# A change to a kernel

A Trainium2 kernel in raw Bass. Each change is traced through the code before it is run; then its result is given, and at the end why.

## The inputs

The reference program's inputs, by name, type and shape:

~~~text
x: float32 [8, 128, 128]
cond_1024: float32 [8, 128]
ctx_1024: float32 [8, 120, 128]
L0_xcond_w_ada: float32 [128, 1152]
L0_xcond_b_ada: float32 [1152]
L0_xcond_w_qkv: float32 [128, 384]
L0_xcond_b_qkv: float32 [384]
L0_xcond_w_so: float32 [128, 128]
L0_xcond_b_so: float32 [128]
L0_xcond_w_q: float32 [128, 128]
L0_xcond_b_q: float32 [128]
L0_xcond_w_kv: float32 [128, 256]
L0_xcond_b_kv: float32 [256]
L0_xcond_w_co: float32 [128, 128]
L0_xcond_b_co: float32 [128]
L0_xcond_w_m1: float32 [128, 1024]
L0_xcond_b_m1: float32 [1024]
L0_xcond_w_m2: float32 [512, 128]
L0_xcond_b_m2: float32 [128]
L1_xcond_W_mod: float32 [128, 768]
L1_xcond_b_mod: float32 [768]
L1_xcond_W_qkv: float32 [128, 384]
L1_xcond_b_qkv: float32 [384]
L1_xcond_W_proj: float32 [128, 128]
L1_xcond_b_proj: float32 [128]
L1_xcond_W_qc: float32 [128, 128]
L1_xcond_b_qc: float32 [128]
L1_xcond_W_kvc: float32 [128, 256]
L1_xcond_b_kvc: float32 [256]
L1_xcond_W_cproj: float32 [128, 128]
L1_xcond_b_cproj: float32 [128]
L1_xcond_W_mlp1: float32 [128, 512]
L1_xcond_b_mlp1: float32 [512]
L1_xcond_W_mlp2: float32 [512, 128]
L1_xcond_b_mlp2: float32 [128]
L2_xcond_Wq: float32 [128, 128]
L2_xcond_bq: float32 [128]
L2_xcond_Wkv: float32 [128, 256]
L2_xcond_bkv: float32 [256]
L2_xcond_Wp: float32 [128, 128]
L2_xcond_bp: float32 [128]
L2_xcond_Wss_q: float32 [128, 256]
L2_xcond_bss_q: float32 [256]
L2_xcond_Wss_kv: float32 [128, 256]
L2_xcond_bss_kv: float32 [256]
L3_xcond_ln1_w: float32 [256, 128]
L3_xcond_ln1_b: float32 [256]
L3_xcond_ln2_w: float32 [256, 128]
L3_xcond_ln2_b: float32 [256]
L3_xcond_ln3_w: float32 [256, 128]
L3_xcond_ln3_b: float32 [256]
L3_xcond_qkv_w: float32 [384, 128]
L3_xcond_sa_out_w: float32 [128, 128]
L3_xcond_q_w: float32 [128, 128]
L3_xcond_k_w: float32 [128, 128]
L3_xcond_v_w: float32 [128, 128]
L3_xcond_ca_out_w: float32 [128, 128]
L3_xcond_ffn_w1: float32 [512, 128]
L3_xcond_ffn_b1: float32 [512]
L3_xcond_ffn_w2: float32 [128, 512]
L3_xcond_ffn_b2: float32 [128]
~~~

## The kernel

This version passes the check below. Parts that the changes do not touch are left out, as marked.

~~~python
from contextlib import ExitStack
import numpy as np
import concourse.bass as bass
from concourse import mybir
F32 = mybir.dt.float32
BF16 = mybir.dt.bfloat16
ALU = mybir.AluOpType
ACT = mybir.ActivationFunctionType
AX = mybir.AxisListType.X
B, L, C, LC = 8, 128, 128, 120
H = 16
D = C // H
G = 4
J = H // G
SHIFT = 32
HID = 512
CH = HID // C
SCALE = float(D) ** -0.5
S = H // 2
R = 2 * D
PARTS = 3
Q_SLOTS = [(0, 3, 2), (0, 2, 1)]
K_SLOTS = [(0, 1, 3), (1, 1, 3), (2, 1, 2)]
TAKEN = -3.0e38
MODS = ["L0a", "L0c", "L0m", "L1a", "L1m", "L2q", "L2kv", "L31", "L32", "L33"]
# ... lines 26 to 31 stand in the diff
        self.ctx, self.rope, self.bias, self.gate, self.act = ctx, rope, bias, gate, act
        self.attn = kind != "mlp"
        self.keys = LC if ctx is not None else L
BLOCKS = [
    Blk("soft", "sa0", mod=0, windows=2, gate=0),
    Blk("topk", "xa0", mod=1, ctx=0, gate=1),
    Blk("mlp", "ml0", mod=2, gate=2, act=ACT.Silu),
    Blk("soft", "sa1", mod=3, gate=3),
    Blk("soft", "xa1", ctx=1),
    Blk("mlp", "ml1", mod=4, gate=4, act=ACT.Gelu_apprx_tanh),
    Blk("soft", "xa2", mod=5, eps=1e-5, ctx=2),
    Blk("soft", "sa3", mod=7, eps=1e-5, rope=True, bias=False),
    Blk("soft", "xa3", mod=8, eps=1e-5, ctx=0, rope=True, bias=False),
# ... lines 45 to 50 stand in the diff
for _k in BLOCKS:
    for _w, _n in ((("q", C), ("k", C), ("qr", C * _k.rope), ("kr", C * _k.rope), ("v", C), ("o", C)) if _k.attn
                   else (("w1", HID * (2 if _k.act == ACT.Silu else 1)), ("w2", HID))):
        if _n:
            WCOL[_k.name, _w] = _at
            _at += _n
WTOT = _at
WSPLIT = [WCOL["xa0", "q"], WCOL["ml0", "w1"], WCOL["sa1", "q"], WCOL["xa2", "q"], WTOT]
# ... lines 59 to 68 left out
CTOT = 642
def build(nc, x, cond_t, ctx_n, ctx_t, wmod, bmod, wts, bias, consts, out, scratch):
    with ExitStack() as ctx:
        def sb(name, shape, dt=F32):
            return ctx.enter_context(nc.sbuf_tensor(name, shape, dt))
        def sem(name):
            return ctx.enter_context(nc.semaphore(name))
        def sems(name, n=G):
            return [sem(f"{name}{i}") for i in range(n)]
        bank_a = [ctx.enter_context(nc.psum_tensor(f"bank_a{i}", [128, 512], F32)) for i in range(2)]
        bank_b = [ctx.enter_context(nc.psum_tensor(f"bank_b{i}", [128, 512], F32)) for i in range(2)]
        bank_o = ctx.enter_context(nc.psum_tensor("bank_o", [128, 512], F32))
        bank_p = ctx.enter_context(nc.psum_tensor("bank_p", [128, 512], F32))
        bank_f = ctx.enter_context(nc.psum_tensor("bank_f", [128, 512], F32))
        bank_m = ctx.enter_context(nc.psum_tensor("bank_m", [128, 512], F32))
# ... lines 84 to 86 left out
        c_sb = sb("c_sb", [128, CTOT])
        wmod_sb = sb("wmod_sb", [128, NVEC * C])
        bmod_sb = sb("bmod_sb", [128, NVEC])
        cond_sb = sb("cond_sb", [128, B])
        scond_sb = sb("scond_sb", [128, B])
        mods = sb("mods", [128, NVEC * B])
        bprime = sb("bprime", [128, NBLK])
        gbias = sb("gbias", [128, GATED * B])
        ctxn_sb = sb("ctxn_sb", [LC, B * C])
        ctx_sb = [sb(f"ctx_sb{i}", [128, B * LC]) for i in range(3)]
        cstat = sb("cstat", [LC, B * 6])
        cmv = sb("cmv", [LC, B * 2])
        ceps = sb("ceps", [LC, 2 * B])
        crstd = sb("crstd", [LC, 2 * B])
        cnorm = sb("cnorm", [LC, 2 * B * C])
# ... lines 102 to 114 left out
        qk = [sb(f"qk{i}", [128, 2 * L]) for i in range(2)]
        ropec = sb("ropec", [128, 2 * L])
        ropes = sb("ropes", [128, 2 * L])
# ... lines 118 to 131 left out
        on = sb("on", [128, C])
        ont = sb("ont", [128, L])
        yt = sb("yt", [128, L])
        top = sb("top", [128, H * 16])
        nbias = sb("nbias", [128, H])
        s3 = sb("s3", [128, H * LC])
        ex = sb("ex", [128, H * LC])
# ... lines 139 to 145 stand in the diff
        gb_made = sem("gb_made")
        c_stat, c_aggr, c_eps, c_rstd, c_norm, c_tr, c_out = (
            sem("c_stat"), sem("c_aggr"), sem("c_eps"), sem("c_rstd"), sem("c_norm"), sem("c_tr"), sem("c_out"))
        st_done, aggr_done, eps_done, rstd_done, xn_done = (
            sem("st_done"), sem("aggr_done"), sem("eps_done"), sem("rstd_done"), sem("xn_done"))
        xnt_done, ht_done, qkp_done, proj_done = sem("xnt_done"), sem("ht_done"), sem("qkp_done"), sem("proj_done")
        ph_done, pr_done, pm_done, parts_done = sem("ph_done"), sem("pr_done"), sem("pm_done"), sem("parts_done")
        parts_out, q_in, k_in = sems("parts_out", 2), sems("q_in", 2), sems("k_in", 2)
        ctx_copied, ropec_done, ropes_done = sem("ctx_copied"), sem("ropec_done"), sem("ropes_done")
        qk_done, v_done, qbd_done = sem("qk_done"), sem("v_done"), sem("qbd_done")
        a_done, a_free = sems("a_done"), sems("a_free")
        m1_done, r1_done, m2_done, mparts_done = sem("m1_done"), sem("r1_done"), sem("m2_done"), sem("mparts_done")
        mpt_done, mt_done = sem("mpt_done"), sem("mt_done")
        t8_done, tmr_done, t16_done, s3_done, mask_done, p_done = (
            sems("t8_done"), sems("tmr_done"), sems("t16_done"), sems("s3_done"), sems("mask_done"), sems("p_done"))
        b_done, pt_done, pv_done = sems("b_done"), sems("pt_done"), sems("pv_done", G - 1)
        o_done, o_free = sem("o_done"), sem("o_free")
        otn_done, rec_done, on_done, ont_done, ontc_done = (
            sem("otn_done"), sem("rec_done"), sem("on_done"), sem("ont_done"), sem("ontc_done"))
        y_done, yt_done, yb_done, xadd_done = sem("y_done"), sem("yt_done"), sem("yb_done"), sem("xadd_done")
        act_done, hid_done = sem("act_done"), sem("hid_done")
        stored = sem("stored")
# ... lines 168 to 173 left out
        def attn_(n):
            return before(n, "soft", "topk")
        def soft_(n):
            return before(n, "soft")
        def topk_(n):
            return before(n, "topk")
# ... lines 180 to 183 left out
        def rope_(n):
            return B * sum(k.rope for k in BLOCKS[:n])
        class At:
# ... lines 187 to 201 left out
            def wait(self, semaphore, base, back=0, carry=None):
                count = self.count(base, back)
                if carry and self.i is not None:
                    self.eng.wait_ge(*carry)
                self.wait_count(semaphore, count)
            def count(self, base, back=0):
                return self.value(1, base + 1 - back)
            def wait_count(self, semaphore, count):
                if self.i is not None or count > 0:
                    self.eng.wait_ge(semaphore, count)
            def wait_dma(self, semaphores, base, dmas, back=0):
                self.wait_count(semaphores[self.u], self.count_dma(base, dmas, back))
            def count_dma(self, base, dmas, back=0):
                unit = 16 * dmas
                return self.value(unit // 2, unit * (base // 2 + 1 - back // 2) - unit // 2 * self.u)
# ... lines 217 to 233 stand in the diff
                        step(*(At(eng, n, c + d, i, held) for d in near))
                for c in (5, 6, 7):
                    step(*(fixed(n, c + d) for d in near))
            step(fixed(NBLK, -1), None, None, None, None)
        def w(k, what, n=C, at=0):
            c = WCOL[k.name, what] + at
            return w_sb[:, c:c + n]
        def bcol(k, what, at=0):
            c = BCOL[k.name, what] + at
# ... lines 243 to 248 left out
            return t[:].rearrange("f (q t) -> f q t", q=2)
        block = ctx.enter_context(nc.Block())
        @block.sync
        def _(sp):
            sp.dma_start(cond_sb[:], cond_t).then_inc(small_in, 16)
# ... lines 254 to 260 stand in the diff
            for s, hi in zip(w_in[1:], WSPLIT[1:]):
                lo = WSPLIT[w_in.index(s) - 1]
                sp.dma_start(w_sb[:, lo:hi], wts[:, lo:hi]).then_inc(s, 16)
            part_of = [scratch[u].rearrange("q p f t -> f (q p) t") for u in range(2)]
            def parts_to_slots(a):
                if not a.k.attn:
                    return
                u, base = a.u, attn_(a.n)
                made, used = a.count(base), a.count(base, 2)
                out = a.count_dma(base, 1)
                q_read, k_read = a.count_dma(base, len(Q_SLOTS), 2), a.count_dma(base, len(K_SLOTS), 2)
                a.wait_count(parts_done, made)
                a.wait_count(q_in[u], q_read)
                a.wait_count(k_in[u], k_read)
                sp.dma_start(part_of[u], parts[u][:].rearrange("f (qp t) -> f qp t", t=L)).then_inc(parts_out[u], 16)
                a.wait_count(parts_out[u], out)
                for i, (tensor, slots, sem_in) in enumerate(((qst[u], Q_SLOTS, q_in[u]), (kst[u], K_SLOTS, k_in[u]))):
                    a.wait_count((qbd_done, b_done[G - 1])[i], used)
                    at = 0
                    for first, n, times in slots:
                        src = scratch[u][i, first:first + n].rearrange("p (r s) t -> (p r) (s t)", s=S)
                        if times > 1:
                            src = src[None].broadcast_to([times, n * R, S * L])
                        sp.dma_start(tensor[at:at + n * times * R, :], src).then_inc(sem_in, 16)
                        at += n * times * R
            pipeline(sp, lambda done, now, nxt, aft, far: parts_to_slots(aft) if aft is not None else None)
            for b in range(B):
                sp.wait_ge(xadd_done, xadd_(NBLK - 1) + b + 1)
                sp.dma_start(out[b, SHIFT:L, :], x_sb[0:L - SHIFT, b * C:(b + 1) * C]).then_inc(stored, 16)
                sp.dma_start(out[b, 0:SHIFT, :], x_sb[L - SHIFT:L, b * C:(b + 1) * C]).then_inc(stored, 16)
            sp.wait_ge(stored, 2 * 16 * B)
        @block.gpsimd
        def _(pool):
# ... lines 294 to 305 left out
            for wd in range(2):
                for j in range(J):
                    for t in vwin[wd]:
                        last = nc.gpsimd.memset(
                            t[64 * wd:64 * wd + 64, :].rearrange("p (g r) -> p g r", g=G)[:, :, 64 * j + 32 + j:64 * j + 33 + j], 1.0)
            last.then_inc(pads_made, 1)
            pool.wait_ge(pads_made, 1)
            def context():
                pool.wait_ge(c_aggr, 1)
                var = cmv[:].rearrange("p (b t) -> p b t", t=2)[:, :, 1]
                for e, eps in enumerate((1e-6, 1e-5)):
                    last = nc.gpsimd.tensor_scalar(ceps[:, e * B:(e + 1) * B], var, eps, None, ALU.add)
# ... lines 318 to 323 stand in the diff
                a.wait(xn_done, all_(a.n), 2, carry=(pads_made, 1))
                nc.gpsimd.tensor_scalar(vareps[:, u:u + 1], mv[:, 2 * u + 1:2 * u + 2], a.k.eps, None, ALU.add).then_inc(eps_done, 1)
                a.wait(eps_done, all_(a.n))
                nc.gpsimd.tensor_tensor(rstd[:, u:u + 1], vareps[:, u:u + 1], half_neg[:, 0:1], ALU.pow).then_inc(rstd_done, 1)
            def context_of(a):
                if a.k.ctx is None:
                    return
                if a.k.ctx and a.first:
                    pool.wait_ge(c_out, 10)
                if a.k.ctx == 0 and a.first:
# ... lines 334 to 347 stand in the diff
                u = a.u
                a.wait(pm_done, attn_(a.n))
                nc.gpsimd.tensor_tensor(part(parts[u], 2), both(pres[u]), part(parts[u], 1), ALU.subtract).then_inc(parts_done, 1)
            def keep_top(a):
                if a.k.kind != "topk":
                    return
                for g in range(G):
                    cols = slice(g * J * LC, (g + 1) * J * LC)
                    a.wait(s3_done[g], topk_(a.n), carry=(pads_made, 1))
                    nc.gpsimd.tensor_scalar(s3[:, cols], s3[:, cols], TAKEN, None, ALU.is_le).then_inc(mask_done[g], 1)
                    a.wait(mask_done[g], topk_(a.n))
                    a.wait(a_free[g], attn_(a.n))
                    a.wait(b_done[g], attn_(a.n), 1)
                    nc.gpsimd.tensor_tensor(pn[:, cols], ex[:, cols], s3[:, cols], ALU.mult).then_inc(p_done[g], 1)
            def step(done, now, nxt, aft, far):
# ... lines 363 to 369 stand in the diff
                if nxt is not None:
                    keep_top(nxt)
            pipeline(pool, step, context)
        @block.scalar
        def _(sc):
            sc.dma_start(x_sb[0:L - SHIFT, :].rearrange("p (b c) -> p b c", b=B), x[:, SHIFT:L, :].rearrange("b t c -> t b c")).then_inc(x_in, 16)
            sc.dma_start(x_sb[L - SHIFT:L, :].rearrange("p (b c) -> p b c", b=B), x[:, 0:SHIFT, :].rearrange("b t c -> t b c")).then_inc(x_in, 16)
            sc.dma_start(w_sb[:, 0:WSPLIT[0]], wts[:, 0:WSPLIT[0]]).then_inc(w_in[0], 16)
            sc.wait_ge(small_in, 64)
            nc.scalar.activation(scond_sb[:], cond_sb[:], ACT.Silu).then_inc(silu_c, 1)
            sc.wait_ge(mods_made, 1)
            sc.preload_act_table(ACT.Exp)
# ... lines 382 to 394 stand in the diff
                a.wait(xnt_done, all_(a.n))
                a.wait(proj_done, all_(a.n), 2)
                if a.k.mod is None:
                    nc.scalar.activation(ht[a.u][:], bank_p[:, 0:L], ACT.Copy).then_inc(ht_done, 1)
                else:
                    nc.scalar.activation(ht[a.u][:], bank_p[:, 0:L], ACT.Identity, bias=mods[:, a.one((NMOD + a.k.mod) * B)],
                                         scale=mods[:, a.one(a.k.mod * B)]).then_inc(ht_done, 1)
            def qk_out(a):
                if not a.k.attn or a.k.rope:
                    return
                u, n, k = a.u, a.k.keys, a.k
                a.wait(qkp_done, attn_(a.n))
                a.wait(parts_done, attn_(a.n), 2)
                if a.first and a.n == 0:
                    sc.wait_ge(pads_made, 1)
                nc.scalar.activation(qk[u][:, 0:L], bank_p[:, 0:L], ACT.Identity, bias=bcol(k, "q"))
                nc.scalar.activation(qk[u][:, L:L + n], bank_p[:, L:L + n], ACT.Identity, bias=bcol(k, "k")).then_inc(qk_done, 1)
            def high_part(a):
                if not a.k.attn:
                    return
                u, base = a.u, attn_(a.n)
                a.wait(qk_done, base)
                a.wait_dma(parts_out, base, 1, 2)
                nc.scalar.activation(part(parts[u], 0), both(qk[u]), ACT.Copy).then_inc(ph_done, 1)
            def v_out(a):
# ... lines 420 to 424 left out
                for wd in range(k.windows):
                    rows = slice(64 * wd, 64 * wd + 64) if k.windows == 2 else slice(0, n)
# ... lines 427 to 431 left out
                last.then_inc(v_done, 1)
            def maxima_out(a):
                if a.k.kind != "soft":
                    return
                a.wait(mpt_done, soft_(a.n))
                a.wait(b_done[G - 1], attn_(a.n), 1)
                nc.scalar.activation(mt[0:3 * H, :], bank_m[0:3 * H, 0:L // 2].bitcast(BF16), ACT.Copy).then_inc(mt_done, 1)
            def weights_out(a, g):
                a.wait(b_done[g], attn_(a.n))
                if g == 1:
                    a.wait(o_done, all_(a.n), 1)
                else:
                    a.wait(pv_done[g - 2 if g else 2], attn_(a.n), 0 if g else 1)
                if a.k.kind == "soft":
                    n, q = (128, 64) if a.k.windows == 2 else (a.k.keys, L)
# ... lines 447 to 463 stand in the diff
                u, k = a.u, a.k
                a.wait(proj_done, all_(a.n))
                a.wait(o_done, all_(a.n), 2)
                for c in range(CH):
                    last = nc.scalar.activation(act[u][:, c * L:(c + 1) * L], bank_b[u][:, c * L:(c + 1) * L], k.act, bias=bcol(k, "b1", c))
                last.then_inc(act_done, 1)
            def gated(a, dst, src):
                k = a.k
                if k.gate is not None:
                    return nc.scalar.activation(dst, src, ACT.Identity, bias=gbias[:, a.one(k.gate * B)],
                                                scale=mods[:, a.one((2 * NMOD + k.gate) * B)])
# ... lines 475 to 477 left out
            def result_out(a):
                a.wait(o_done, all_(a.n))
                if a.k.attn:
                    a.wait(otn_done, attn_(a.n), 1)
                    nc.scalar.activation(ot[:], bank_o[:, 0:2 * L], ACT.Copy).then_inc(o_free, 1)
                else:
                    a.wait(yb_done, all_(a.n), 1)
                    gated(a, yt[:], bank_o[:, 0:L]).then_inc(o_free, 1)
            def heads_out(a):
                if not a.k.attn:
                    return
                a.wait(ont_done, attn_(a.n))
                nc.scalar.activation(ont[:], bank_f[:, 0:L], ACT.Copy).then_inc(ontc_done, 1)
            def branch_out(a):
                if not a.k.attn:
                    return
                a.wait(y_done, attn_(a.n))
                gated(a, yt[:], bank_f[:, 0:L]).then_inc(yt_done, 1)
            def step(done, now, nxt, aft, far):
                attn = now is not None and now.k.attn
                if aft is not None:
                    modulate(aft)
                if aft is not None:
                    qk_out(aft)
                if attn:
# ... lines 503 to 558 stand in the diff
                    a.wait(xadd_done, xadd_(a.n - 1))
                a.wait(rstd_done, all_(a.n), 2)
                nc.vector.bn_stats(stat[:, 6 * u:6 * u + 6], x_sb[:, a.span(C)]).then_inc(st_done, 1)
                a.wait(st_done, all_(a.n), carry=(x_in, 32))
                nc.vector.bn_aggr(mv[:, 2 * u:2 * u + 2], stat[:, 6 * u:6 * u + 6]).then_inc(aggr_done, 1)
            def normalise(a):
# ... lines 565 to 567 left out
                nc.vector.tensor_scalar(xn[u][:], x_sb[:, a.span(C)], mv[:, 2 * u:2 * u + 1], rstd[:, u:u + 1],
                                        ALU.subtract, ALU.mult).then_inc(xn_done, 1)
            def rotate(a):
                if not (a.k.attn and a.k.rope):
                    return
                u, n, base = a.u, a.k.keys, rope_(a.n)
                parts = [(0, L, "cos", "sin")]
                parts.append((L, n, "cosc", "sinc") if a.k.ctx is not None else (L, n, "cos", "sin"))
                a.wait(qkp_done, attn_(a.n))
                a.wait(qk_done, attn_(a.n), 1)
                for at, m, c, s in parts:
                    last = nc.vector.tensor_tensor(ropec[:, at:at + m], bank_p[:, at:at + m], c_sb[:, CCOL[c]:CCOL[c] + m], ALU.mult)
                last.then_inc(ropec_done, 1)
# ... lines 581 to 586 stand in the diff
                u, base = a.u, attn_(a.n)
                a.wait(ph_done, base)
                a.wait(parts_done, base, 2)
                nc.vector.tensor_tensor(both(pres[u]), both(qk[u]), part(parts[u], 0), ALU.subtract).then_inc(pr_done, 1)
                a.wait(pr_done, base)
                nc.vector.tensor_copy(part(parts[u], 1), both(pres[u])).then_inc(pm_done, 1)
            def spread(a):
# ... lines 594 to 596 left out
                a.wait_dma(q_in, attn_(a.n), len(Q_SLOTS))
                a.wait(b_done[G - 1], attn_(a.n), 2)
# ... lines 599 to 601 left out
            def maximum(a, g):
                n = L // a.k.windows if a.k.ctx is None else LC
                a.wait(a_done[g], attn_(a.n))
                a.wait(mparts_done, soft_(a.n), 1)
                nc.vector.tensor_reduce(nmax[:, g * J:(g + 1) * J], heads4(bank_a[g % 2][:, 0:J * n], n), AX, ALU.max,
                                        negate=True).then_inc(a_free[g], 1)
            def split(a):
                base = soft_(a.n)
                for g in range(G):
                    a.wait(a_free[g], attn_(a.n))
                a.wait(mpt_done, base, 1)
                nc.vector.tensor_copy(mparts[:, 0:H], nmax[:]).then_inc(m1_done, 1)
                a.wait(m1_done, base)
                nc.vector.tensor_tensor(mres[:], nmax[:], mparts[:, 0:H], ALU.subtract).then_inc(r1_done, 1)
                a.wait(r1_done, base)
                nc.vector.tensor_copy(mparts[:, H:2 * H], mres[:]).then_inc(m2_done, 1)
                a.wait(m2_done, base)
                nc.vector.tensor_tensor(mparts[:, 2 * H:3 * H], mres[:], mparts[:, H:2 * H], ALU.subtract).then_inc(mparts_done, 1)
            def take_top(a, g):
                base = topk_(a.n)
                heads = range(g * J, (g + 1) * J)
                a.wait(a_done[g], attn_(a.n), carry=(x_in, 32))
                a.wait(p_done[g], base, 1, carry=(x_in, 32))
# ... lines 625 to 627 left out
                a.wait(t8_done[g], base)
# ... lines 629 to 633 left out
                last.then_inc(tmr_done[g], 1)
                a.wait(tmr_done[g], base, carry=(x_in, 32))
# ... lines 636 to 638 left out
                a.wait(t16_done[g], base, carry=(x_in, 32))
# ... lines 640 to 648 left out
            def divide(a):
                if not a.k.attn:
                    return
                a.wait(otn_done, attn_(a.n))
                f = bank_f[:, 0:4 * 64].rearrange("p (g r) -> p g r", g=G)
                nc.vector.reciprocal(rec[:].rearrange("p (g j) -> p g j", g=G), f[:, :, 32:36]).then_inc(rec_done, 1)
                a.wait(rec_done, attn_(a.n))
                nc.vector.tensor_tensor(
                    on[:].rearrange("p (g j d) -> p g j d", g=G, j=J), f[:, :, 0:32].rearrange("p g (j d) -> p g j d", d=D),
                    rec[:].rearrange("p (g j) -> p g j", g=G)[:, :, :, None].broadcast_to([128, G, J, D]), ALU.mult).then_inc(on_done, 1)
            def add(a):
                a.wait(yb_done, all_(a.n))
                nc.vector.tensor_tensor(x_sb[:, a.span(C)], x_sb[:, a.span(C)], bank_f[:, 0:C], ALU.add).then_inc(xadd_done, 1)
# ... lines 662 to 671 left out
            def attention_biases():
                ve.wait_ge(bp_mm, 1)
# ... lines 674 to 679 left out
                ve.wait_ge(bp_made, 1)
                for n, k in enumerate(BLOCKS):
                    if k.gate is not None:
                        gate = mods[:, (2 * NMOD + k.gate) * B:(2 * NMOD + k.gate + 1) * B]
                        last = nc.vector.tensor_scalar(gbias[:, k.gate * B:(k.gate + 1) * B], gate, bprime[:, n:n + 1], None, ALU.mult)
                last.then_inc(gb_made, 1)
            def step(done, now, nxt, aft, far):
                if now is not None and now.first and now.n == 0:
                    attention_biases()
                if far is not None:
                    stats(far)
                if done is not None:
                    divide(done)
                top = nxt is not None and nxt.k.kind == "topk"
# ... lines 694 to 701 stand in the diff
                if far is not None:
                    normalise(far)
                if nxt is not None:
                    if not top:
# ... lines 706 to 744 stand in the diff
                pe.wait_ge(bp_made, 1)
            def transpose_x(a):
                a.wait(xn_done, all_(a.n))
                a.wait(ht_done, all_(a.n), 1)
                if a.first:
                    if a.n and BLOCKS[a.n - 1].attn:
                        pe.wait_ge(qk_done, attn_(a.n))
                elif a.k.attn:
                    a.wait(qk_done, attn_(a.n), 1)
                nc.tensor.transpose(bank_p[:, 0:L], xn[a.u][:], ident).then_inc(xnt_done, 1)
            def project_qk(a):
# ... lines 756 to 761 left out
                src = cslot[u][:, 0:n] if k.ctx is not None else ht[u][:]
                last = nc.tensor.matmul(bank_p[:, 0:L], w(k, "q"), ht[u][:], start=True, stop=True)
                last = nc.tensor.matmul(bank_p[:, L:L + n], w(k, "k"), src, start=True, stop=True)
                if k.rope:
                    nc.tensor.matmul(bank_p[:, 256:256 + L], w(k, "qr"), ht[u][:], start=True, stop=True)
                    last = nc.tensor.matmul(bank_p[:, 384:384 + n], w(k, "kr"), src, start=True, stop=True)
                last.then_inc(qkp_done, 1)
            def project_v(a):
                if not a.k.attn:
                    return
                u, k, n = a.u, a.k, a.k.keys
# ... lines 773 to 778 stand in the diff
                    a.wait(mt_done, soft_(a.n), 1)
                nc.tensor.matmul(bank_m[0:n, 128:256], src, w(k, "v"), start=True, stop=True).then_inc(proj_done, 1)
            def scores_by_row(a, g):
                u, k = a.u, a.k
                nw = k.windows
                n = L // nw if k.ctx is None else LC
                if g == 0:
                    a.wait(qbd_done, attn_(a.n))
                    a.wait_dma(k_in, attn_(a.n), len(K_SLOTS))
                if a.first and g == 0 and a.n and BLOCKS[a.n - 1].act == ACT.Silu:
                    pe.wait_ge(hid_done, mlp_(a.n))
                a.wait(a_free[g - 2], attn_(a.n), 0 if g >= 2 else 1)
                for wd in range(nw):
                    rows = slice(64 * wd, 64 * wd + 64) if nw == 2 else slice(0, L)
                    for j in range(J):
                        s, hj = g * 2 + j // 2, j % 2
                        last = nc.tensor.matmul(
                            bank_a[g % 2][rows, j * n:(j + 1) * n], qbd[u][:, (hj * S + s) * L + rows.start:(hj * S + s) * L + rows.stop],
                            kst[u][:, s * L + wd * n:s * L + wd * n + n], start=True, stop=True)
                last.then_inc(a_done[g], 1)
            def maxima_in(a):
                if a.k.kind != "soft":
                    return
                a.wait(mparts_done, soft_(a.n), carry=(consts_made, 1))
                a.wait(v_done, attn_(a.n), carry=(consts_made, 1))
                nc.tensor.transpose(bank_m[0:3 * H, 0:L // 2].bitcast(BF16), mparts[:], identb[:]).then_inc(mpt_done, 1)
            def scores_by_key(a, g):
                u, k = a.u, a.k
                bank = bank_b[g % 2]
                if a.first and g < 2 and a.n and not BLOCKS[a.n - 1].attn:
                    pe.wait_ge(act_done, mlp_(a.n))
                a.wait(pt_done[g - 2], attn_(a.n), 0 if g >= 2 else 1)
                if k.kind == "topk":
                    a.wait(p_done[g], topk_(a.n))
# ... lines 813 to 819 left out
                for wd in range(nw):
                    for s in (2 * g, 2 * g + 1):
                        queries = qbd[u][:].rearrange("p (j s t) -> p j s t", j=2, s=S)[:, :, s, wd * q:(wd + 1) * q]
                        at = s % 2 * 2 * q
                        nc.tensor.matmul(bank[n * wd:n * wd + n, at:at + 2 * q], kst[u][:, s * L + n * wd:s * L + n * wd + n], queries,
                                         start=s == 2 * g, stop=False, skip_group_check=True)
            def less_maxima(a, g):
# ... lines 827 to 831 left out
                if g == 0:
                    a.wait(mt_done, soft_(a.n), carry=(consts_made, 1))
# ... lines 834 to 839 left out
            def weigh(a, g):
# ... lines 841 to 843 left out
                a.wait(pt_done[g], attn_(a.n))
                if g == 0:
                    a.wait(v_done, attn_(a.n))
                    a.wait(o_free, all_(a.n), 1)
                out_rows = slice(64 * (g % 2), 64 * (g % 2) + 64)
                for wd in range(k.windows):
                    at = g // 2 * L + wd * q
# ... lines 851 to 874 left out
            def branch_back(a):
# ... lines 876 to 880 left out
                nc.tensor.transpose(bank_f[:, 0:C], yt[:], ident).then_inc(yb_done, 1)
            def hidden(a):
# ... lines 883 to 889 left out
                if a.i is None and a.c < 2 and BLOCKS[a.n - 1].attn:
                    pe.wait_ge(pt_done[2 + u], attn_(a.n))
                    pe.wait_ge(a_free[2 + u], attn_(a.n))
# ... lines 893 to 898 left out
            def down(a):
# ... lines 900 to 904 left out
                src = hid[u] if k.act == ACT.Silu else act[u]
# ... lines 906 to 909 left out
            def step(done, now, nxt, aft, far):
                attn = now is not None and now.k.attn
                rows = nxt is not None and nxt.k.attn
                top = rows and nxt.k.kind == "topk"
# ... lines 914 to 945 left out
                if rows and not top:
                    scores_by_row(nxt, 0)
                if attn:
                    weigh(now, 1)
                if done is not None:
                    project_out(done)
                if rows and not top:
                    scores_by_row(nxt, 1)
# ... lines 954 to 977 stand in the diff
    p = np.arange(128)
    c[:, 0:128] = np.eye(128)
    c[p, CCOL["headmask"] + p % R // D] = 1.0
    r = np.arange(3 * H)
    c[r, CCOL["sel"] + r % H] = 1.0
    half = D // 2
    inv = (1.0 / np.float32(10000.0) ** (np.arange(half, dtype=np.float32) / np.float32(half))).astype(np.float32)
    feature = FEATURES % D
    sign = np.where(feature < half, -1.0, 1.0).astype(np.float32)[:, None]
# ... lines 987 to 991 left out
def kernel(**inputs):
    import concourse.bacc as bacc
    from concourse.bass_utils import run_bass_kernel_spmd
    a = {k: np.asarray(v) for k, v in inputs.items()}
    def l0(s): return a["L0_xcond_" + s]
    def l1(s): return a["L1_xcond_" + s]
    def l2(s): return a["L2_xcond_" + s]
    def l3(s): return a["L3_xcond_" + s]
    def cut(m, i): return m[..., i * C:(i + 1) * C]
    ada, mod, l2q, l2k = (l0("w_ada"), l0("b_ada")), (l1("W_mod"), l1("b_mod")), (l2("Wss_q"), l2("bss_q")), (l2("Wss_kv"), l2("bss_kv"))
    l3n = [(l3(f"ln{i}_w").T, l3(f"ln{i}_b")) for i in (1, 2, 3)]
# ... lines 1003 to 1009 stand in the diff
    def cols(v): return list(v.reshape(-1, C))
    def biases(v, n):
        return [u[FEATURES] if i < n else u for i, u in enumerate(cols(v))]
    def spread(m, n, extra=slice(None)):
        return np.concatenate([cut(m, i)[:, extra][:, FEATURES] if i < n else cut(m, i) for i in range(m.shape[1] // C)], axis=1)
# ... lines 1015 to 1049 left out
~~~

## The check

Each version is built for the chip and then run in the instruction-level simulator with its race detector on. The run must end, and the outputs must be finite and agree with the reference within bounds. A version can fail by a data race, a semaphore race, a deadlock, NaN or inf, wrong values, a read of memory that it has not written, or a refusal by the build. The simulator fills memory that was never written with NaN and refuses most reads of bytes that still belong to an earlier tile.

## Change 1, to the kernel above

~~~diff
--- before.py
+++ after.py
@@ -26,6 +26,8 @@
 GATED = 5
 NMOD = len(MODS)
 NVEC = 2 * NMOD + GATED
+FIRST = [0, NMOD, 2 * NMOD]
+VECS = FIRST + [v for v in range(NVEC) if v not in FIRST]
 class Blk:
     def __init__(self, kind, name, mod=None, eps=1e-6, windows=1, ctx=None, rope=False, bias=True, gate=None, act=None):
         self.kind, self.name, self.mod, self.eps, self.windows = kind, name, mod, eps, windows
@@ -45,6 +47,7 @@
     Blk("mlp", "ml3", mod=9, eps=1e-5, act=ACT.Gelu),
 ]
 NBLK = len(BLOCKS)
+FIRST_MLP = [k.attn for k in BLOCKS].index(False)
 BIASED = [n for n, k in enumerate(BLOCKS) if k.bias and k.attn]
 WCOL = {}
 _at = 0
@@ -139,7 +142,7 @@
         pn = sb("pn", [128, H * LC])
         act = [sb(f"act{i}", [128, HID]) for i in range(2)]
         hid = [sb(f"hid{i}", [128, HID]) for i in range(2)]
-        x_in, w_in, small_in, wmod_in, ctx_in = sem("x_in"), sems("w_in", 5), sem("small_in"), sem("wmod_in"), sem("ctx_in")
+        x_in, w_in, small_in, wmod_in, ctx_in = sem("x_in"), sems("w_in", 5), sem("small_in"), sems("wmod_in", 2), sem("ctx_in")
         silu_c, consts_made, pads_zero, pads_made = sem("silu_c"), sem("consts_made"), sem("pads_zero"), sem("pads_made")
         mods_mm, mods_add, mods_made, bp_mm, bp_made = (
             sem("mods_mm"), sem("mods_add"), sem("mods_made"), sem("bp_mm"), sem("bp_made"))
@@ -217,17 +220,19 @@
             @property
             def first(self):
                 return self.i is None and self.c == 0
-        def pipeline(eng, step, context=None):
+        def pipeline(eng, step, early=None, late=None):
             def fixed(n, c):
                 n, c = n + c // B, c % B
                 return At(eng, n, c) if 0 <= n < NBLK else None
             near = (-1, 0, 1, 2, 3)
             for c in (-3, -2, -1):
                 step(*(fixed(0, c + d) for d in near))
-                if c == -2 and context is not None:
-                    context()
+                if c == -2 and early:
+                    early()
             for n in range(NBLK):
                 step(*(fixed(n, d) for d in near))
+                if n == FIRST_MLP and late:
+                    late()
                 with eng.Fori(0, 2) as i:
                     for c in (1, 2):
                         held = {}
@@ -254,7 +259,9 @@
             sp.dma_start(bmod_sb[:], bmod).then_inc(small_in, 16)
             sp.dma_start(b_sb[:], bias).then_inc(small_in, 16)
             sp.dma_start(c_sb[:], consts).then_inc(small_in, 16)
-            sp.dma_start(wmod_sb[:], wmod).then_inc(wmod_in, 16)
+            cut = len(FIRST) * C
+            sp.dma_start(wmod_sb[:, 0:cut], wmod[:, 0:cut]).then_inc(wmod_in[0], 16)
+            sp.dma_start(wmod_sb[:, cut:], wmod[:, cut:]).then_inc(wmod_in[1], 16)
             sp.dma_start(ctx_sb[0][:], ctx_t).then_inc(ctx_in, 16)
             sp.dma_start(ctxn_sb[:].rearrange("p (b c) -> p b c", b=B), ctx_n.rearrange("b s c -> s b c")).then_inc(ctx_in, 16)
             lo = 0
@@ -318,6 +325,13 @@
                 last.then_inc(c_eps, 1)
                 pool.wait_ge(c_eps, 1)
                 nc.gpsimd.tensor_tensor(crstd[:], ceps[:], half_neg[0:LC, :], ALU.pow).then_inc(c_rstd, 1)
+                pool.wait_ge(c_rstd, 1)
+                for e in range(2):
+                    for b in range(B):
+                        last = nc.gpsimd.tensor_scalar(
+                            cnorm[:, (e * B + b) * C:(e * B + b + 1) * C], ctxn_sb[:, b * C:(b + 1) * C], cmv[:, 2 * b:2 * b + 1],
+                            crstd[:, e * B + b:e * B + b + 1], ALU.subtract, ALU.mult)
+                    last.then_inc(c_norm, 1)
             def rstd_of(a):
                 u = a.u
                 a.wait(aggr_done, all_(a.n), carry=(pads_made, 1))
@@ -334,14 +348,6 @@
                     pool.wait_ge(ctx_in, 32)
                 a.wait(proj_done, all_(a.n), 2)
                 nc.gpsimd.tensor_copy(cslot[a.u][:], ctx_sb[a.k.ctx][:, a.span(LC)]).then_inc(ctx_copied, 1)
-            def rotated(a):
-                if not (a.k.attn and a.k.rope):
-                    return
-                n, base = L + a.k.keys, rope_(a.n)
-                a.wait(ropec_done, base)
-                a.wait(ropes_done, base)
-                a.wait(parts_done, attn_(a.n), 2)
-                nc.gpsimd.tensor_tensor(qk[a.u][:, 0:n], ropec[:, 0:n], ropes[:, 0:n], ALU.add).then_inc(qk_done, 1)
             def low_part(a):
                 if not a.k.attn:
                     return
@@ -363,7 +369,6 @@
                 if far is not None:
                     rstd_of(far)
                 if aft is not None:
-                    rotated(aft)
                     low_part(aft)
                 if far is not None:
                     context_of(far)
@@ -382,13 +387,13 @@
             def context():
                 for i in range(2):
                     sc.wait_ge(c_tr, i + 1)
-                    nc.scalar.activation(ctx_sb[1][:, i * 4 * LC:(i + 1) * 4 * LC], bank_b[i][:, 0:4 * LC], ACT.Copy).then_inc(c_out, 1)
+                    nc.scalar.activation(ctx_sb[1][:, i * 4 * LC:(i + 1) * 4 * LC], bank_m[:, 0:4 * LC], ACT.Copy).then_inc(c_out, 1)
                 kv = MODS.index("L2kv")
                 for b in range(B):
                     if b % 4 == 0:
                         sc.wait_ge(c_tr, 3 + b // 4)
                     nc.scalar.activation(
-                        ctx_sb[2][:, b * LC:(b + 1) * LC], (bank_o, bank_f)[b // 4][:, b % 4 * LC:(b % 4 + 1) * LC], ACT.Identity,
+                        ctx_sb[2][:, b * LC:(b + 1) * LC], bank_m[:, b % 4 * LC:(b % 4 + 1) * LC], ACT.Identity,
                         bias=mods[:, (NMOD + kv) * B + b:(NMOD + kv) * B + b + 1],
                         scale=mods[:, kv * B + b:kv * B + b + 1]).then_inc(c_out, 1)
             def modulate(a):
@@ -447,17 +452,14 @@
                     nc.scalar.activation(pt[g % 2][0:n, 0:J * q], bank_b[g % 2][0:n, 0:J * q], ACT.Exp, scale=SCALE).then_inc(pt_done[g], 1)
                 else:
                     nc.scalar.activation(pt[g % 2][0:LC, :], bank_b[g % 2][0:LC, :], ACT.Copy).then_inc(pt_done[g], 1)
-            def top_exp(a):
-                if a.k.kind != "topk":
-                    return
-                for g in range(G):
-                    a.wait(tmr_done[g], topk_(a.n))
-                    a.wait(p_done[g], topk_(a.n), 1)
-                    for j in range(J):
-                        h = g * J + j
-                        last = nc.scalar.activation(ex[:, h * LC:(h + 1) * LC], bank_a[g % 2][:, j * LC:(j + 1) * LC], ACT.Exp,
-                                                    bias=nbias[:, h:h + 1], scale=SCALE)
-                    last.then_inc(a_free[g], 1)
+            def top_exp(a, g):
+                a.wait(tmr_done[g], topk_(a.n))
+                a.wait(p_done[g], topk_(a.n), 1)
+                for j in range(J):
+                    h = g * J + j
+                    last = nc.scalar.activation(ex[:, h * LC:(h + 1) * LC], bank_a[g % 2][:, j * LC:(j + 1) * LC], ACT.Exp,
+                                                bias=nbias[:, h:h + 1], scale=SCALE)
+                last.then_inc(a_free[g], 1)
             def hidden_out(a):
                 if a.k.attn:
                     return
@@ -503,56 +505,68 @@
                     maxima_out(now)
                 if aft is not None:
                     high_part(aft)
+                top = nxt is not None and nxt.k.kind == "topk"
                 if attn:
                     weights_out(now, 0)
                 if nxt is not None:
                     v_out(nxt)
                 if attn:
                     weights_out(now, 1)
+                if top:
+                    top_exp(nxt, 0)
                 if done is not None:
                     heads_out(done)
                 if attn:
                     weights_out(now, 2)
                 if done is not None:
                     branch_out(done)
+                if top:
+                    top_exp(nxt, 1)
                 if attn:
                     weights_out(now, 3)
                 if now is not None:
                     result_out(now)
                     if now.first and now.n == 0:
+                        sc.wait_ge(mods_made, 2)
                         sc.wait_ge(gb_made, 1)
+                if top:
+                    top_exp(nxt, 2)
+                    top_exp(nxt, 3)
                 if nxt is not None:
-                    top_exp(nxt)
                     hidden_out(nxt)
-            pipeline(sc, step, context)
+            pipeline(sc, step, late=context)
         @block.vector
         def _(ve):
             ve.wait_ge(small_in, 64)
             nc.vector.tensor_copy(identb[:], ident)
             nc.vector.tensor_copy(sel[:].rearrange("p (h n) -> p h n", h=H), selcol[:, :, None].broadcast_to([128, H, 128])).then_inc(consts_made, 1)
+            ve.wait_ge(ctx_in, 32)
+            for b in range(B):
+                last = nc.vector.bn_stats(cstat[:, 6 * b:6 * b + 6], ctxn_sb[:, b * C:(b + 1) * C])
+            last.then_inc(c_stat, 1)
+            ve.wait_ge(c_stat, 1)
+            for b in range(B):
+                last = nc.vector.bn_aggr(cmv[:, 2 * b:2 * b + 2], cstat[:, 6 * b:6 * b + 6])
+            last.then_inc(c_aggr, 1)
+            def add_biases(bank, lo, hi):
+                return nc.vector.tensor_tensor(
+                    mods[:, lo * B:hi * B].rearrange("p (v b) -> p v b", b=B), bank[:, lo * B:hi * B].rearrange("p (v b) -> p v b", b=B),
+                    bmod_sb[:, lo:hi, None].broadcast_to([128, hi - lo, B]), ALU.add)
             ve.wait_ge(mods_mm, 1)
-            nc.vector.tensor_tensor(mods[:].rearrange("p (v b) -> p v b", b=B), bank_p[:, 0:NVEC * B].rearrange("p (v b) -> p v b", b=B),
-                                    bmod_sb[:, :, None].broadcast_to([128, NVEC, B]), ALU.add).then_inc(mods_add, 1)
+            for v in FIRST:
+                last = add_biases(bank_p, v, v + 1)
+            last.then_inc(mods_add, 1)
             ve.wait_ge(mods_add, 1)
-            nc.vector.tensor_scalar(mods[:, 0:NMOD * B], mods[:, 0:NMOD * B], 1.0, None, ALU.add).then_inc(mods_made, 1)
+            nc.vector.tensor_scalar(mods[:, 0:B], mods[:, 0:B], 1.0, None, ALU.add).then_inc(mods_made, 1)
             ve.wait_ge(x_in, 32)
             nc.vector.tensor_copy(rec[:, 0:1], ident[:, 0:1]).then_inc(xadd_done, 1)
-            def context():
-                ve.wait_ge(ctx_in, 32)
-                for b in range(B):
-                    last = nc.vector.bn_stats(cstat[:, 6 * b:6 * b + 6], ctxn_sb[:, b * C:(b + 1) * C])
-                last.then_inc(c_stat, 1)
-                ve.wait_ge(c_stat, 1)
-                for b in range(B):
-                    last = nc.vector.bn_aggr(cmv[:, 2 * b:2 * b + 2], cstat[:, 6 * b:6 * b + 6])
-                last.then_inc(c_aggr, 1)
-                ve.wait_ge(c_rstd, 1)
-                for e in range(2):
-                    for b in range(B):
-                        last = nc.vector.tensor_scalar(
-                            cnorm[:, (e * B + b) * C:(e * B + b + 1) * C], ctxn_sb[:, b * C:(b + 1) * C], cmv[:, 2 * b:2 * b + 1],
-                            crstd[:, e * B + b:e * B + b + 1], ALU.subtract, ALU.mult)
-                    last.then_inc(c_norm, 1)
+            def other_modulations():
+                ve.wait_ge(mods_mm, 2)
+                for lo, hi in ((1, NMOD), (NMOD + 1, 2 * NMOD), (2 * NMOD + 1, NVEC)):
+                    last = add_biases(bank_o, lo, hi)
+                last.then_inc(mods_add, 1)
+                ve.wait_ge(mods_add, 2)
+                nc.vector.tensor_scalar(mods[:, B:NMOD * B], mods[:, B:NMOD * B], 1.0, None, ALU.add).then_inc(mods_made, 1)
             def stats(a):
                 u = a.u
                 if a.n:
@@ -581,6 +595,10 @@
                 for at, m, c, s in parts:
                     last = nc.vector.tensor_tensor(ropes[:, at:at + m], bank_p[:, 256 + at:256 + at + m], c_sb[:, CCOL[s]:CCOL[s] + m], ALU.mult)
                 last.then_inc(ropes_done, 1)
+                a.wait(ropec_done, base)
+                a.wait(ropes_done, base)
+                a.wait(parts_done, attn_(a.n), 2)
+                nc.vector.tensor_tensor(qk[u][:, 0:L + n], ropec[:, 0:L + n], ropes[:, 0:L + n], ALU.add).then_inc(qk_done, 1)
             def split_qk(a):
                 if not a.k.attn:
                     return
@@ -694,8 +712,6 @@
                 if top:
                     spread(nxt)
                     row_stage(nxt, 0)
-                    if done is not None:
-                        add(done)
                 if aft is not None:
                     rotate(aft)
                     split_qk(aft)
@@ -706,39 +722,48 @@
                         spread(nxt)
                     for g in range(1 if top else 0, G):
                         row_stage(nxt, g)
-                        if g == 1 and done is not None and not top:
+                        if g == 1 and done is not None:
                             add(done)
                     if nxt.k.kind == "soft":
                         split(nxt)
                     hidden_gate(nxt)
                 elif done is not None:
                     add(done)
-            pipeline(ve, step, context)
+            pipeline(ve, step, other_modulations)
         @block.tensor
         def _(pe):
-            pe.wait_ge(wmod_in, 16)
+            def modulations(vecs, bank):
+                for v in vecs:
+                    m = v % NMOD if v < 2 * NMOD else v - 2 * NMOD
+                    src = cond_sb if MODS[m].startswith("L3") else scond_sb
+                    at = VECS.index(v) * C
+                    last = nc.tensor.matmul(bank[:, v * B:(v + 1) * B], wmod_sb[:, at:at + C], src[:], start=True, stop=True)
+                last.then_inc(mods_mm, 1)
+            pe.wait_ge(wmod_in[0], 16)
             pe.wait_ge(silu_c, 1)
-            for v in range(NVEC):
-                m = v % NMOD if v < 2 * NMOD else v - 2 * NMOD
-                src = cond_sb if MODS[m].startswith("L3") else scond_sb
-                last = nc.tensor.matmul(bank_p[:, v * B:(v + 1) * B], wmod_sb[:, v * C:(v + 1) * C], src[:], start=True, stop=True)
-            last.then_inc(mods_mm, 1)
+            modulations(FIRST, bank_p)
             pe.wait_ge(w_in[0], 16)
             pe.wait_ge(mods_made, 1)
             pe.wait_ge(consts_made, 1)
+            def other_modulations():
+                pe.wait_ge(wmod_in[1], 16)
+                modulations(VECS[len(FIRST):], bank_o)
             def context():
+                n = FIRST_MLP
+                pe.wait_ge(v_done, attn_(n))
+                pe.wait_ge(mt_done, soft_(n))
                 for i in range(4):
-                    if i % 2 == 0:
-                        pe.wait_ge(c_norm, i // 2 + 1)
-                    bank = (bank_b[0], bank_b[1], bank_o, bank_f)[i]
+                    pe.wait_ge(c_norm, i // 2 + 1)
+                    if i:
+                        pe.wait_ge(c_out, (0, 1, 2, 6)[i])
                     for r in range(4):
                         at = (4 * i + r) * C
-                        last = nc.tensor.transpose(bank[:, r * LC:(r + 1) * LC], cnorm[:, at:at + C], c_sb[0:LC, 0:LC])
+                        last = nc.tensor.transpose(bank_m[:, r * LC:(r + 1) * LC], cnorm[:, at:at + C], c_sb[0:LC, 0:LC])
                     last.then_inc(c_tr, 1)
             def rest_of_setup():
                 for s in w_in[1:]:
                     pe.wait_ge(s, 16)
-                pe.wait_ge(c_out, 10)
+                pe.wait_ge(mods_made, 2)
                 for i, n in enumerate(BIASED):
                     last = nc.tensor.matmul(bank_f[:, i:i + 1], w(BLOCKS[n], "o"), bcol(BLOCKS[n], "v"), start=True, stop=True)
                 last.then_inc(bp_mm, 1)
@@ -773,6 +798,8 @@
                 src = cslot[u][:, 0:n] if k.ctx is not None else ht[u][:]
                 a.wait(v_done, attn_(a.n), 1)
                 if a.first:
+                    if a.n == FIRST_MLP + 1:
+                        pe.wait_ge(c_out, 10)
                     if a.n:
                         pe.wait_ge(mt_done, soft_(a.n))
                 elif k.kind == "soft":
@@ -954,24 +981,19 @@
                 if attn:
                     scores_by_key(now, 3)
                     less_maxima(now, 3)
-                early = rows and not top
-                if early:
+                if rows:
                     scores_by_row(nxt, 2)
                 if done is not None:
                     branch_back(done)
                 if attn:
                     weigh(now, 2)
-                if early:
+                if rows:
                     scores_by_row(nxt, 3)
                 if attn:
                     weigh(now, 3)
-                if rows:
-                    if not early:
-                        scores_by_row(nxt, 2)
-                        scores_by_row(nxt, 3)
-                elif nxt is not None:
+                if nxt is not None and not rows:
                     hidden(nxt)
-            pipeline(pe, step, context)
+            pipeline(pe, step, other_modulations, context)
 FEATURES = np.array([D * (2 * s + r // D) + r % D for r in range(R) for s in range(S)])
 def shape_constants():
     c = np.zeros((128, CTOT), np.float32)
@@ -1003,7 +1025,8 @@
     scales = [(ada, 1), (ada, 4), (ada, 7), (mod, 1), (mod, 4), (l2q, 0), (l2k, 0)] + [(m, 0) for m in l3n]
     shifts = [(ada, 0), (ada, 3), (ada, 6), (mod, 0), (mod, 3), (l2q, 1), (l2k, 1)] + [(m, 1) for m in l3n]
     gates = [(ada, 2), (ada, 5), (ada, 8), (mod, 2), (mod, 5)]
-    wmod = np.concatenate([cut(m[0], i) for m, i in scales + shifts + gates], axis=1)
+    vectors = scales + shifts + gates
+    wmod = np.concatenate([cut(vectors[v][0][0], vectors[v][1]) for v in VECS], axis=1)
     bmod = np.stack([cut(m[1], i) for m, i in scales + shifts + gates], axis=1)
     swap = (np.arange(C) // D) * D + (np.arange(C) + D // 2) % D
     def down(m): return m.reshape(CH, C, C).transpose(1, 0, 2).reshape(C, HID)
~~~

### Trace

1. Hunks in order.
 - `FIRST`, `VECS`, `FIRST_MLP` are new. `wmod_in` becomes two semaphores.
 - `pipeline` takes `early` (after c=-2) and `late` (after the first step of block `FIRST_MLP`).
 - The wmod DMA is cut in two at 3*128 columns.
 - Pool computes `cnorm` and increments `c_norm`. `rotated` leaves Pool.
 - ACT's context reads `bank_m` only and runs late. `top_exp` is split by group.
 - ACT gains a wait for `mods_made` 2.
 - DVE does the context statistics first and the modulations in two parts (`bank_p`, `bank_o`). `rotate` gains the final add into `qk`. `add(done)` moves after group 1 for top blocks.
 - PE makes modulations in two parts, does the context transposes in `bank_m` late, and waits for `c_out` 10 in `project_v`. `scores_by_row` 2 and 3 come earlier for top blocks.
 - The host permutes `wmod` by `VECS`.

2. Constants. NMOD is 10, so NVEC is 25, FIRST is [0, 10, 20] and VECS is those followed by the other 22. `wmod` is concatenated by VECS, and PE takes `at = VECS.index(v) * C`, so v=10 reads columns 128..255, inside the first DMA (0..383). `bmod` stays in v order and is indexed by v. The index of the first False in `k.attn` is 2 (`ml0`). Values agree.

3. First modulations. PE writes `bank_p` columns 0..7, 80..87 and 160..167 after `wmod_in[0]` 16 and `silu_c` 1. DVE waits for `mods_mm` 1, adds the three, waits for `mods_add` 1, adds 1.0 to `mods[:, 0:8]`, and increments `mods_made`. Block 0 uses mod 0: scale 0..7, shift 80..87. ACT waits for `mods_made` 1 before `modulate`, and PE waits for it before reusing `bank_p`.

4. Second modulations. After c=-2, PE waits for `wmod_in[1]` and writes `bank_o`, with every matmul `start=True` and nothing accumulated. DVE adds v ranges 1..9, 11..19 and 21..24, exactly the remainder; `mods` columns 8..79, 88..159 and 168..199 do not overlap what ACT is reading. Can PE's `weigh` overwrite `bank_o` while DVE still reads it? The place of the `rest_of_setup` call is left out, but item 0's chain suffices: DVE's `split(nxt)` at c=-1 follows `other_modulations` with its wait for `mods_add` 2; that gives `mparts_done`, then `mpt_done`, `mt_done`, and PE's `less_maxima` before `pt_done` and `weigh`. The order exists.

5. Who reads the other vectors? DVE's gate biases follow `bp_mm`, which follows `mods_made` 2 on PE. ACT waits for `mods_made` 2 and `gb_made` 1 in step (0,0), before the first `branch_out` at step (0,1) and before block 1's `modulate` near (0,6). Item 0's `modulate` reads only FIRST. Nothing reads early.

6. Context statistics. DVE waits for `ctx_in` 32 (two DMAs, issued by sync with no waits before them), then for `c_stat`, then increments `c_aggr`. Pool's early context waits for `c_aggr`, `c_eps` and `c_rstd`, then makes `cnorm` with [120,1] scalars in SBUF; no PSUM operand is present, which matters because the Trainium skill's PSUM page bars GpSimd from PSUM. `ctxn_sb` reaches Pool through `c_aggr`. Increments reach 1 after e=0 and 2 after e=1.

7. Late context in `bank_m`. Step (2,0) has done=(1,7), now=(2,0). PE waits for `v_done` 16 and `mt_done` 8, the totals of both attention blocks, covering ACT's last reads of `bank_m`. Trips: i=0 needs `c_norm` 1; i=1 needs `c_out` 1; i=2 needs `c_norm` 2 and `c_out` 2; i=3 needs `c_out` 6. ACT gives `c_out` 1, 2, then 3..6 for b=0..3, then 7..10. At i=3 all four reads of the third bankful are finished. 4*120=480 columns fit in 512. Is `bank_m` touched by the MLP? `project_v` and `maxima_in` return for it, and `hidden_out` reads `bank_b`. Block 3's first `project_v` waits for `c_out` 10.

8. Consumers. `ctx_sb[1]` is first copied for block 4 and `ctx_sb[2]` for block 6; Pool waits for `c_out` 10 at their first item. PE's and ACT's contexts follow the same step of each, and Pool's `cnorm` comes far earlier, so no cycle forms.

9. Rotation on DVE. `ropec_done` and `ropes_done` are waited on by DVE itself before the add; the Trainium skill's Vector page says DRAIN does not make a same-engine read safe, and these waits close that. `parts_done` back 2 frees `qk[u]`. The next item's overwrite of `ropec` waits for `qk_done` back 1. At the change of incrementer, block 7 item 0 waits for every earlier `qk_done`, so DVE's increments are ordered after ACT's. `high_part` on ACT waits only on `qk_done`, and DVE has already issued it before `split_qk` waits for `ph_done`. No cycle.

10. Topk reordering, a middle step. Does PE's earlier `scores_by_row(nxt, 2)` deadlock? It waits for `a_free[0]`, from `top_exp(nxt, 0)`, which follows ACT's `weights_out(now, 1)`. That needs `b_done[1]`, issued by PE earlier, and `tmr_done[0]`, from DVE's first row stage. The top block's rows 0 and 1 on PE are in left-out lines before the printed `project_out`, since the printed calls exclude top. PE's `branch_back` needs `yt_done`; ACT gets there via `weights_out(now, 2)`, needing `b_done[2]` and `pv_done[0]`, both earlier on PE.

11. Then `scores_by_row(nxt, 3)` needs `a_free[1]`, from `top_exp(nxt, 1)`, needing DVE's row stage 1. DVE now runs that before `add(done)`, so it does not hang on `yb_done`. `weigh(now, 3)` needs `weights_out(now, 3)`, next on ACT. `top_exp` 2 and 3 follow `result_out`; DVE stage 2 follows `add`, whose `yb_done` PE has issued by then. Bank reuse is held by `a_free` as before, and `ex` by `p_done` back 1. At the last topk step nxt is an MLP, so `top` is false and `hidden` runs.

12. `add(done)` moved later: `stats` for block n waits for `xadd_done` of the same item a block earlier, several steps back, so the order holds.

13. No fault survives. The riskiest new access is the late reuse of `bank_m`, closed by `v_done`, `mt_done` and `pe.wait_ge(c_out, 10)`; the left-out PE lines are the remaining uncertainty. The forecast is a pass.

Verdict before the run: it passes the check (chance of passing: 85 in 100).

### Result

The version passed the check.

## Why change 1 passed

A near version failed with a semaphore race:

~~~text
SemaphoreRace: PE (I-7702) waits for semaphore $107 wmod_in >= 16, which can be met by SP (I-56) (incremented it to 16) and also by SP (I-57) (incremented it to 32): on hardware the wait may pass after either.
~~~

From that version to this one:

~~~diff
--- before.py
+++ after.py
@@ -143,5 +143,5 @@
         act = [sb(f"act{i}", [128, HID]) for i in range(2)]
         hid = [sb(f"hid{i}", [128, HID]) for i in range(2)]
-        x_in, w_in, small_in, wmod_in, ctx_in = sem("x_in"), sems("w_in", 5), sem("small_in"), sem("wmod_in"), sem("ctx_in")
+        x_in, w_in, small_in, wmod_in, ctx_in = sem("x_in"), sems("w_in", 5), sem("small_in"), sems("wmod_in", 2), sem("ctx_in")
         silu_c, consts_made, pads_zero, pads_made = sem("silu_c"), sem("consts_made"), sem("pads_zero"), sem("pads_made")
         mods_mm, mods_add, mods_made, bp_mm, bp_made = (
@@ -261,6 +261,6 @@
             sp.dma_start(c_sb[:], consts).then_inc(small_in, 16)
             cut = len(FIRST) * C
-            sp.dma_start(wmod_sb[:, 0:cut], wmod[:, 0:cut]).then_inc(wmod_in, 16)
-            sp.dma_start(wmod_sb[:, cut:], wmod[:, cut:]).then_inc(wmod_in, 16)
+            sp.dma_start(wmod_sb[:, 0:cut], wmod[:, 0:cut]).then_inc(wmod_in[0], 16)
+            sp.dma_start(wmod_sb[:, cut:], wmod[:, cut:]).then_inc(wmod_in[1], 16)
             sp.dma_start(ctx_sb[0][:], ctx_t).then_inc(ctx_in, 16)
             sp.dma_start(ctxn_sb[:].rearrange("p (b c) -> p b c", b=B), ctx_n.rearrange("b s c -> s b c")).then_inc(ctx_in, 16)
@@ -740,5 +740,5 @@
                     last = nc.tensor.matmul(bank[:, v * B:(v + 1) * B], wmod_sb[:, at:at + C], src[:], start=True, stop=True)
                 last.then_inc(mods_mm, 1)
-            pe.wait_ge(wmod_in, 16)
+            pe.wait_ge(wmod_in[0], 16)
             pe.wait_ge(silu_c, 1)
             modulations(FIRST, bank_p)
@@ -747,5 +747,5 @@
             pe.wait_ge(consts_made, 1)
             def other_modulations():
-                pe.wait_ge(wmod_in, 32)
+                pe.wait_ge(wmod_in[1], 16)
                 modulations(VECS[len(FIRST):], bank_o)
             def context():
~~~

The split of the `wmod` load is the place where the near version broke. The first modulations need only the first slice, so PE must wait for one of two DMAs that SP issues back to back with nothing between them.

In the near version both DMAs increment one `wmod_in`, and PE runs `pe.wait_ge(wmod_in, 16)`. The message says that wait, PE (I-7702), can be met by SP (I-56), which brings it to 16, and also by SP (I-57), which brings it to 32. The DMA skill page gives the mechanism: up to 16 engines each post +1, and with two DMAs in flight on one semaphore the later one's early completions can fill the count. PE could then read unlanded columns of `wmod_sb[:, 0:cut]`; that was not run.

This version uses `sems("wmod_in", 2)`. `.then_inc(wmod_in[0], 16)` is the only printed increment that `pe.wait_ge(wmod_in[0], 16)` can count, and the second slice is held by `pe.wait_ge(wmod_in[1], 16)` in `other_modulations`. The deciding rule, that a partial count must not be reachable by another DMA in flight, comes from the message and that page.

The trace in hindsight. The forecast was right. Step 3 decided it, by gating the first matmuls on "`wmod_in[0]` 16" after step 1 recorded that `wmod_in` became two semaphores. It never asked what one shared count would have allowed, and step 13 ranked `bank_m` as riskiest instead.

One sentence of step 9 is false: `high_part` does not wait only on `qk_done`, since it also runs `a.wait_dma(parts_out, base, 1, 2)`. That second wait is for the parts DMA of two items back, not for DVE's work on the present item, so the step's conclusion of no cycle stands. The recounted columns 0..383, the `c_out` thresholds 1, 2, 6, 10 and the `mods` ranges agree with the code.

Steps 4, 5, 10 and 11 lean partly on left-out lines: the call of `rest_of_setup`, the early topk rows and the body of `row_stage`. The pass settles for the checker the doubts about `bank_o`, `bank_m` and the topk order; it settles nothing for the chip.

To carry over. When one load is split into two DMAs in flight together and a consumer waits for only the first, check that each DMA increments its own semaphore; a wait for 16 on a shared one can be met by the wrong DMA.
